# A change to a kernel

A Trainium2 kernel in raw Bass. Each change is traced through the code before it is run; then its result is given, and at the end why.

## The inputs

From the reference program:

~~~python
kernel_name = 'mk_cond_resid_d2_seqx_r4_108ae1'
~~~

The reference program's inputs, by name, type and shape:

~~~text
x: float32 [8, 256, 1024]
condB_coeff: float32 [8]
itok_B_6_15: int32 [8]
mask_Bx4096x4096_ik1: int32 [8, 1024, 1024]
L0_cond_W: float32 [1024, 1024]
L0_cond_b: float32 [1024]
L1_cond_base_weight: float32 [1024, 1024]
L1_cond_base_bias: float32 [1024]
L1_cond_lora_A_w: float32 [32, 16, 1024]
L1_cond_lora_B_w: float32 [32, 1024, 16]
~~~

## The kernel

This version passes the check below. Parts that the changes do not touch are left out, as marked.

~~~python
from contextlib import ExitStack
import concourse.bass as bass
from concourse import mybir
F32 = mybir.dt.float32
F32R = mybir.dt.float32r
I32 = mybir.dt.int32
ALU = mybir.AluOpType
ACT = mybir.ActivationFunctionType
P = 128
Q = 32
HALF = 512
def two_layer_kernel(nc, x, coeff, ids, mask, W0, b0, W1, b1, lora_a, lora_b, out):
    NB, S, D = x.shape
    NL, R, _ = lora_a.shape
    KT = D // P
    KH = KT // 2
    ST = S // P
    NS = NB * KT
    MS = 3
    WS = 2
    assert (NB, S, D, R) == (8, 256, 1024, 16) and NB * R == P
    X, Y, V, L, L1B, HB = 0, 1, 2, 3, 4, 6
    W0T = (6, 7)
    W1T = (1, 3, 7)
    BLOCKS = {"P1": "B11", "P2": "B21", "P3": "B22", "P4": "T4", "P5": "T1", "P6": "T2", "P7": "T3"}
    place = {}
    for name, first, tiles in (("B21", 0, 4), ("B11", 4, 3), ("B22", 7, 4), ("T3", 11, 3), ("T1", 14, 4), ("T2", 18, 4), ("T4", 22, 4)):
        for i in range(tiles):
            place[name, i] = first + i
    place["B11", 3] = place["B21", 3]
    place["T3", 3] = place["B22", 3]
    kept = ("B21", "B11", "B22", "T3")
    w1_order = (4, 5, 6, 7, 0, 1, 2, 3)
    W1S = 5
# ... lines 35 to 41 stand in the diff
        def sb(name, shape, dt=F32):
            return ctx.enter_context(nc.sbuf_tensor(name, shape, dt))
# ... lines 44 to 49 left out
        def over(name, tile, shape, dt=F32):
            return nc.alloc_sbuf_tensor_at(name, shape, dt, offset=wt_at + place[tile] * 4096)
        whi = sb("whi", [P, WS, KT, P], F32R)
        wm_at = nc.sbuf_base
# ... lines 54 to 59 stand in the diff
        xt = nc.alloc_sbuf_tensor_at("xt", [P, KT, 3, S], F32, offset=xbuf_at)
        xraw = sb("xraw", [P, P // Q, S])
        xrows = over("xrows", ("T3", 0), [P, ST, D])
        yab = sb("yab", [P, KH, 4, P], F32R)
        first_a = over("first_a", ("T4", 0), [P, KH, 2, P], F32R)
# ... lines 65 to 75 left out
        w1raw = [nc.alloc_sbuf_tensor_at(f"w1raw{s}", [P, KT, P], F32, offset=zst_at + s * 4096) for s in range(2)]
# ... lines 77 to 84 left out
        ident = sb("ident", [P, P])
# ... lines 86 to 89 left out
        id_row = sb("id_row", [1, NB], I32)
        ps = ctx.enter_context(nc.psum_tensor("ps", [P, 8, HALF], F32))
# ... lines 92 to 101 left out
        x_in = [sem(f"x_in{st}") for st in range(ST)]
        rows_in = [sem(f"rows_in{st}") for st in range(ST)]
# ... lines 104 to 117 left out
        ident_set = sem("ident_set")
# ... lines 119 to 126 left out
        rows_turned = sem("rows_turned")
        units_turned = sem("units_turned")
# ... lines 129 to 136 left out
        raw = {name: sem(f"raw_{name}") for name in ("B11", "B22", "T1", "T2", "T3", "T4_half", "T4")}
        tile_hi = {name: sem(f"hi_{name}") for name in BLOCKS.values()}
        tile_lo = {name: sem(f"lo_{name}") for name in BLOCKS.values()}
        x_turned = sem("x_turned")
        x_hi = sem("x_hi")
        x_lo = sem("x_lo")
# ... lines 143 to 145 left out
        l1_done = sem("l1_done")
# ... lines 147 to 163 left out
        def tile(name, i, part, batch=None):
            if i == KH - 1 and name in ("B11", "T3") and batch in (None, 0):
                return spare[:, 0 if name == "B11" else 1, part, :]
            return wt[:, place[name, i], part, :]
        def raw_tile(name, i):
            if i == KH - 1 and name in ("B11", "T3"):
                return spare_raw[:, 0 if name == "B11" else 1, 1, :]
            return wt_raw[:, place[name, i], 1, :]
        def wm_chunk(n):
            if MS <= n < KT:
                return first_wm[:, n - MS, :]
            return wm[:, n if n < KT else (n - KT) % MS, :]
        def wm_chunk_lo(n):
# ... lines 177 to 182 stand in the diff
        split = {"D": 1, "S2": 2, "S4": 3, "S1": 4}
        def sum_raw(name):
            rows = 0 if name == "S4" else 1
            cs = slice(0, KH) if name in ("D", "S2") else slice(KH, KT)
# ... lines 187 to 194 left out
        def _(sp):
            def load_mask(n):
                b, c = divmod(n, KT)
                if n >= KT:
                    sp.wait_ge(l1_done, (n - MS if n >= KT + MS else n - KT) + 1)
                src = mask[b].rearrange("(p k) o -> p k o", k=KT)[:, :, c * P:(c + 1) * P]
                dst = wm_chunk(n).bitcast(I32).rearrange("p (k o) -> p k o", k=KT)
# ... lines 202 to 215 stand in the diff
                s = w1_order.index(c)
                if s >= W1S:
                    sp.wait_ge(units_turned, w1_turned(w1_order[s - W1S], 1))
                elif s >= 2:
# ... lines 220 to 231 stand in the diff
            def move_bias():
                sp.wait_ge(consts_set, 1)
                sp.wait_ge(bias_hi, 1)
                sp.dma_start(bt[80:81, :].bitcast(F32), b1hi[:, :].bitcast(F32)).then_inc(bias_moved, 16)
                sp.wait_ge(bias_lo, 1)
                sp.dma_start(bt[81:82, :].bitcast(F32), b1lo[:, :].bitcast(F32)).then_inc(bias_moved, 16)
            def store_a():
                sp.wait_ge(a_lo, 2)
                sp.dma_start(a_parts.rearrange("e p f -> p e f"), xbuf[:, :, 0, :].bitcast(F32)).then_inc(a_stored, 16)
            def store_b():
                sp.wait_ge(b_hi, 2)
                sp.dma_start(b_parts[0].rearrange("p (k f) -> p k f", k=KT), xbuf[:, :, 0, P:2 * P].bitcast(F32)).then_inc(b_stored[0], 16)
# ... lines 244 to 255 left out
            def load_b11(b):
                sp.wait_ge(v_sum, 2 * (b - 1) + 1)
                if b == 1:
                    sp.wait_ge(tile_stored["B11"], 16)
                    sp.wait_ge(tile_stored["B21"], 16)
                    sp.wait_ge(raw["T4"], KH)
                load_tile("B11", first_in)
            def load_b21(b):
                sp.wait_ge(x_sum, 4 * b + 1)
                load_tile("B21", first_in)
            def load_t3(b):
                sp.wait_ge(y_sum, 2 * b)
                if b == 1:
                    sp.wait_ge(tile_stored["B22"], 16)
                    sp.wait_ge(tile_stored["T3"], 16)
                load_tile("T3", second_in)
            def load_b22(b):
                sp.wait_ge(x_sum, 4 * b + 3)
                load_tile("B22", second_in)
            def load_at(b):
                if b == 0:
                    sp.wait_ge(a_stored, 16)
                else:
                    sp.wait_ge(h_done, b)
                sp.dma_start(at[:, :, :, :].bitcast(F32), a_parts[b].rearrange("p (k t r) -> p k t r", k=KT, t=2)).then_inc(at_in, 16)
# ... lines 281 to 291 left out
            def store_z(b, q):
# ... lines 293 to 295 left out
                    sp.wait_ge(z_dve, 4 * b + (1, 4, 0, 3)[q])
# ... lines 297 to 351 stand in the diff
            load_b21(1)
            load_mask(17)
            store_tile("B22")
            store_z(0, 3)
            load_mask(18)
# ... lines 357 to 388 left out
        def _(pool):
# ... lines 390 to 397 left out
            def make_t2(i):
                pool.wait_ge(raw["T1"], i + 1)
                if i == 1:
                    pool.wait_ge(bias_moved, 32)
                nc.gpsimd.tensor_tensor(raw_tile("T2", i), raw_tile("B22", i), raw_tile("T1", i),
                                        ALU.subtract).then_inc(raw["T2"], 1)
            def make_t4(i):
                pool.wait_ge(tile_lo["B21"], i + 1)
# ... lines 406 to 408 left out
                half = raw_tile("T4", i)
                nc.gpsimd.tensor_tensor(half, tile("B21", i, 1).bitcast(F32), raw_tile("T2", i),
                                        ALU.subtract).then_inc(raw["T4_half"], 1)
                pool.wait_ge(raw["T4_half"], i + 1)
                nc.gpsimd.tensor_tensor(half, half, tile("B21", i, 0).bitcast(F32), ALU.add).then_inc(raw["T4"], 1)
            def pool_tile_lo(name, i):
                pool.wait_ge(tile_hi[name], i + 1)
                nc.gpsimd.tensor_tensor(tile(name, i, 1), raw_tile(name, i), tile(name, i, 0).bitcast(F32), ALU.subtract).then_inc(tile_lo[name], 1)
            def make_d(b):
                pool.wait_ge(y_made, KT * b + 4)
                nc.gpsimd.tensor_tensor(sum_raw("D"), sum_raw("D"), yraw[:, 0:KH, 0:P], ALU.subtract).then_inc(s_made, 1)
            def make_sums(b):
                pool.wait_ge(y_made, KT * b + 8)
                pool.wait_ge(s_lo, 4 * b + split["D"])
                nc.gpsimd.tensor_tensor(sum_raw("S2"), sum_raw("D"), yraw[:, KH:KT, P:2 * P], ALU.add).then_inc(s_made, 1)
                pool.wait_ge(s_made, 4 * b + made["S2"])
                pool.wait_ge(y_lo, KT * b + 8)
                nc.gpsimd.tensor_tensor(sum_raw("S1"), sum_raw("S2"), yraw[:, 0:KH, 0:P], ALU.add).then_inc(s_made, 1)
                nc.gpsimd.tensor_tensor(sum_raw("S4"), sum_raw("S4"), sum_raw("S2"), ALU.subtract).then_inc(s_made, 1)
            nc.gpsimd.memset(ident[:, :], 0.0).then_inc(ident_set, 1)
# ... lines 429 to 448 left out
            eye_w1(7)
# ... lines 450 to 459 stand in the diff
            nc.gpsimd.tensor_copy(xt[:, :, 0, 0:P].rearrange("p o (b r) -> p o b r", b=NB),
# ... lines 461 to 465 left out
                pool_tile_lo("B22", i)
# ... lines 467 to 471 left out
        def _(act):
            def copy_w0(c, h):
# ... lines 474 to 494 stand in the diff
            def half_y(n):
                b, c = divmod(n, KT)
                act.wait_ge(l1_done, n + 1)
                if n == 0:
                    act.wait_ge(b0_moved, 1)
                if b > 0 and c < KH:
                    act.wait_ge(s_made, 4 * (b - 1) + made["S4"])
                    act.wait_ge(s_lo, 4 * (b - 1) + split["S2"])
                elif b > 0:
                    act.wait_ge(s_lo, 4 * (b - 1) + split["S1"])
                nc.scalar.activation(yraw[:, c, :], ps[:, l1_bank(n), S:2 * S], ACT.Identity, bias=b0col[:, c:c + 1]).then_inc(y_half, 1)
            def y_parts_hi(n):
                b, c = divmod(n, KT)
                act.wait_ge(y_made, n + 1)
                if c < KH:
# ... lines 510 to 513 left out
                    nc.scalar.activation(dst, yraw[:, c, 0:P], ACT.Copy).then_inc(y_hi, 1)
                else:
                    if b > 0:
                        act.wait_ge(x_sum, 4 * b + 1)
                    nc.scalar.activation(yab[:, c - KH, 0:2, :], yraw[:, c, :].rearrange("p (s m) -> p s m", s=2), ACT.Copy).then_inc(y_hi, 1)
            def sum_hi(name, b):
# ... lines 520 to 524 left out
                elif name == "S4":
                    act.wait_ge(x_sum, 4 * b + 2)
                elif name == "S1":
                    act.wait_ge(x_sum, 4 * b + 3)
                nc.scalar.activation(sum_part(name, 0), sum_raw(name), ACT.Copy).then_inc(s_hi, 1)
            def tile_first_hi(i):
                act.wait_ge(units_turned, w1_turned(KH + i, 0))
                nc.scalar.activation(tile("B21", i, 0), ps[:, W1T[(w1_turned(KH + i, 0) - 1) % 3], :], ACT.Copy).then_inc(tile_hi["B21"], 1)
            def copy_raw(name, i):
                c, h = (i, 0) if name == "B11" else (KH + i, 1)
                u = w1_turned(c, h)
                act.wait_ge(units_turned, u)
                nc.scalar.activation(raw_tile(name, i), ps[:, W1T[(u - 1) % 3], :], ACT.Copy).then_inc(raw[name], 1)
            def block_hi(name, i):
                act.wait_ge(raw[name], i + 1)
                nc.scalar.activation(tile(name, i, 0), raw_tile(name, i), ACT.Copy).then_inc(tile_hi[name], 1)
            def a_parts_hi(h):
                act.wait_ge(a_turned, h + 1)
                dst = xbuf[:, :, 0, :].rearrange("p e (k t r) -> p k e t r", k=KT, t=2)[:, 4 * h:4 * h + 4, :, 0, :]
                nc.scalar.activation(dst, ps[:, (X, V)[h], :].rearrange("p (k e r) -> p k e r", k=4, e=NB), ACT.Copy).then_inc(a_hi, 1)
            def b_parts_hi(h):
                act.wait_ge(b_turned, h + 1)
                nc.scalar.activation(b_view(0)[:, 4 * h:4 * h + 4, :, :], ps[:, (7, L)[h], :].rearrange("p (o k m) -> p o k m", o=4, k=KT),
                                     ACT.Copy).then_inc(b_hi, 1)
            def h_parts_hi(b):
# ... lines 550 to 554 left out
                nc.scalar.activation(ht[0:2 * R, :], ps[0:2 * R, HB, 0:S], ACT.Copy).then_inc(h_hi, 1)
                nc.scalar.activation(ht[64:64 + R, :], ps[0:R, HB, S:2 * S], ACT.Copy).then_inc(h_hi, 1)
                act.wait_ge(h_hi, 3 * b + 1)
                nc.scalar.activation(ht[96:96 + R, :], ht[0:R, :].bitcast(F32), ACT.Copy).then_inc(h_hi, 1)
            def read_x(b, i):
# ... lines 560 to 563 left out
                elif i < 2:
                    act.wait_ge(tile_stored["B11"], 16)
                else:
                    act.wait_ge(tile_stored["T3"], 16)
                nc.scalar.activation(zst[:, q, :], ps[:, X, :], ACT.Copy).then_inc(z_act, 1)
            act.dma_start(cs_col[:, :], coeff.rearrange("(b e) -> b e", e=1)).then_inc(coeff_in, 16)
# ... lines 570 to 603 stand in the diff
            a_parts_hi(1)
# ... lines 605 to 660 stand in the diff
                if c == 1:
# ... lines 662 to 669 stand in the diff
                    sum_hi("S4", a)
                if c == 3:
                    sum_hi("S1", a)
                if c == 5:
                    sum_hi("D", b)
# ... lines 675 to 677 left out
                if c == 6:
                    read_x(b, 0)
                    y_parts_hi(n - 2)
                    y_parts_hi(n - 1)
                if c == 7 and b + 1 < NB:
                    rows_hi(b + 1, 0)
# ... lines 684 to 689 stand in the diff
            read_x(b, 1)
            sum_hi("S4", b)
            read_x(b, 2)
            sum_hi("S1", b)
            read_x(b, 3)
# ... lines 695 to 701 stand in the diff
                if b >= 2:
                    dve.wait_ge(l1_done, KT * (b - 1))
                nc.vector.transpose(xt[:, :, lo_half(b), st * P:(st + 1) * P].rearrange("p k (n q) -> p n k q", q=Q),
                                    xraw[:, :, :].rearrange("p n (i k) -> p n k i", k=KT)).then_inc(x_turned, 1)
            def rows_lo(b, g):
# ... lines 707 to 716 stand in the diff
                dve.wait_ge(mask_in[c], 16 * (b + 1))
                if b == 0:
                    dve.wait_ge(w0_copied, 2 * (c + 1))
                chunk = wm_chunk(n)
                nc.vector.scalar_tensor_tensor(chunk, chunk.bitcast(I32), cs_twice[:, b:b + 1], w0t[:, c, :, :].rearrange("p k o -> p (k o)"),
                                               ALU.mult, ALU.add).then_inc(w_made, 1)
            def chunk_lo(n):
# ... lines 724 to 730 stand in the diff
                row = yraw[:, n % KT, :]
                nc.vector.tensor_tensor(row, ps[:, l1_bank(n), 0:S], row, ALU.add).then_inc(y_made, 1)
            def y_parts_lo(n):
                b, c = divmod(n, KT)
                dve.wait_ge(y_hi, n + 1)
                if c < KH:
                    hi, lo = (first_a[:, c, t, :] if b == 0 else yab[:, c, 2 * t, :] for t in range(2))
                    nc.vector.tensor_tensor(lo, yraw[:, c, 0:P], hi.bitcast(F32), ALU.subtract).then_inc(y_lo, 1)
                else:
                    nc.vector.tensor_tensor(yab[:, c - KH, 2:4, :], yraw[:, c, :].rearrange("p (s m) -> p s m", s=2),
                                            yab[:, c - KH, 0:2, :].bitcast(F32), ALU.subtract).then_inc(y_lo, 1)
            def sum_lo(name, b):
                dve.wait_ge(s_hi, 4 * b + split[name])
                nc.vector.tensor_tensor(sum_part(name, 1), sum_raw(name), sum_part(name, 0).bitcast(F32), ALU.subtract).then_inc(s_lo, 1)
            def tile_first_lo(i):
                dve.wait_ge(tile_hi["B21"], i + 1)
                nc.vector.tensor_tensor(tile("B21", i, 1), ps[:, W1T[(w1_turned(KH + i, 0) - 1) % 3], :], tile("B21", i, 0).bitcast(F32),
                                        ALU.subtract).then_inc(tile_lo["B21"], 1)
            def make_t1(i):
                u = w1_turned(i, 1)
                dve.wait_ge(units_turned, u)
                dve.wait_ge(raw["B11"], i + 1)
                nc.vector.tensor_tensor(raw_tile("T1", i), ps[:, W1T[(u - 1) % 3], :], raw_tile("B11", i),
                                        ALU.subtract).then_inc(raw["T1"], 1)
            def make_t3(i):
                u = w1_turned(i, 1)
                dve.wait_ge(raw["B22"], i + 1)
                if i == 2:
                    dve.wait_ge(bias_moved, 32)
                nc.vector.tensor_tensor(raw_tile("T3", i), ps[:, W1T[(u - 1) % 3], :], raw_tile("B22", i),
                                        ALU.subtract).then_inc(raw["T3"], 1)
            def block_lo(name, i):
                dve.wait_ge(tile_hi[name], i + 1)
                if name == "B11":
                    dve.wait_ge(raw["T1"], i + 1)
                elif name == "T1":
                    dve.wait_ge(raw["T2"], i + 1)
                elif name == "T2":
                    dve.wait_ge(raw["T4_half"], i + 1)
                nc.vector.tensor_tensor(tile(name, i, 1), raw_tile(name, i), tile(name, i, 0).bitcast(F32), ALU.subtract).then_inc(tile_lo[name], 1)
# ... lines 771 to 780 left out
            def h_parts_lo(b):
                dve.wait_ge(h_hi, 3 * b + 2)
                nc.vector.tensor_tensor(ht[32:32 + 2 * R, :], ps[0:2 * R, HB, 0:S], ht[0:2 * R, :].bitcast(F32),
                                        ALU.subtract).then_inc(h_lo, 1)
# ... lines 785 to 792 left out
            def sum_c22(b):
                dve.wait_ge(l_sum, b + 1)
                dve.wait_ge(z_dve, 4 * b + 2)
                nc.vector.tensor_tensor(zst[:, 3, :], ps[:, L, :], zst[:, 3, :], ALU.add).then_inc(z_dve, 1)
# ... lines 797 to 801 left out
            nc.vector.tensor_scalar(cs_rows[:, :], ht[0:NB, 0:P].bitcast(F32), cs_col[:, 0:1], None, ALU.mult).then_inc(coeff_spread, 1)
            dve.wait_ge(coeff_turned, 1)
            nc.vector.tensor_scalar(cs_twice[:, :], ps[:, L1B + 1, 0:NB], 2.0, None, ALU.mult).then_inc(coeff_made, 1)
# ... lines 805 to 838 stand in the diff
            make_w(10)
            chunk_lo(10)
            make_t1(0)
            make_t3(0)
            block_lo("B11", 0)
# ... lines 844 to 940 stand in the diff
            sum_c12(b - 1)
            sum_lo("S2", b)
            h_parts_lo(b)
# ... lines 944 to 950 left out
        def _(pe):
            def turn_w0(c, h):
# ... lines 953 to 955 left out
                slab = w0raw[c][:, :].rearrange("p (j k) -> p k j", k=KT)
# ... lines 957 to 964 stand in the diff
                op.then_inc(rows_turned, 1)
            def turn_w1(c):
                s = w1_order.index(c)
                pe.wait_ge(w1_eyed, s + 1)
                for h in range(2):
                    u = w1_turned(c, h)
                    if u > 3:
                        last, half = w1_order[(u - 4) // 2], (u - 4) % 2
                        if last >= KH and half == 0:
                            pe.wait_ge(tile_lo["B21"], last - KH + 1)
                        elif last >= KH:
                            pe.wait_ge(raw["B22"], last - KH + 1)
                        elif half == 0:
                            pe.wait_ge(raw["B11"], last + 1)
                        else:
                            pe.wait_ge(raw["T3"], last + 1)
                    for m in range(4):
                        op = nc.tensor.transpose(ps[:, W1T[(u - 1) % 3], m * P:(m + 1) * P], w1raw[s % W1S][:, 4 * h + m, :], ident[:, :])
                    op.then_inc(units_turned, 1)
            def turn_a():
                pe.wait_ge(a_in, 16 * NB)
                for h in range(2):
                    for m in range(4):
                        op = nc.tensor.transpose(ps[:, (X, V)[h], m * P:(m + 1) * P], araw[:, (4 * h + m) * P:(4 * h + m + 1) * P], ident[:, :])
                    op.then_inc(a_turned, 1)
            def turn_b():
                pe.wait_ge(b_sorted, 1)
                pe.wait_ge(raw["T3"], KH)
# ... lines 993 to 996 left out
            def layer1(n, ks):
                b, c = divmod(n, KT)
                bank = l1_bank(n)
                lo = wm_chunk_lo(n).rearrange("p (k o) -> p k o", k=KT)
                both = slice(0, 2) if b % 2 == 0 else slice(1, 3)
# ... lines 1002 to 1008 left out
                for k in ks:
                    if n == 0 and k % KH == 0:
# ... lines 1011 to 1017 stand in the diff
                if ks[-1] == KT - 1:
                    op.then_inc(l1_done, 1)
            def adapter_h(b):
# ... lines 1021 to 1031 left out
            def adapter_h_rest(b):
                pe.wait_ge(s_lo, 4 * b + split["D"])
# ... lines 1034 to 1043 left out
            def product(name, b):
                bank = {"P2": V, "P5": Y, "P3": Y}.get(name, X)
# ... lines 1046 to 1089 left out
                    nc.tensor.matmul(ps[:, bank, :], hi, t_hi, start=(i == 0 and name in ("P1", "P2", "P5")), stop=False, skip_group_check=True)
# ... lines 1091 to 1098 left out
            def finish(b, q):
                st, oh = divmod(q, 2)
# ... lines 1101 to 1108 left out
                bank, signal = ((V, v_sum), (Y, y_sum), (X, x_sum), (L, l_sum))[q]
# ... lines 1110 to 1113 left out
            turn_w0(0, 1)
            pe.wait_ge(coeff_spread, 1)
# ... lines 1116 to 1122 stand in the diff
            pe.wait_ge(coeff_made, 2)
            nc.tensor.transpose(ps[:, L1B + 1, 0:KT], b0row[:, :], ident[0:KT, 0:KT]).then_inc(b0_turned, 1)
            for n in range(0, KT):
# ... lines 1126 to 1166 stand in the diff
            for n in range(2 * KT, NS):
                b, c = divmod(n, KT)
                a = b - 1
                layer1(n, range(0, 8))
# ... lines 1171 to 1223 left out
~~~

## The check

Each version is built for the chip and then run in the instruction-level simulator with its race detector on. The run must end, and the outputs must be finite and agree with the reference within bounds. A version can fail by a data race, a semaphore race, a deadlock, NaN or inf, wrong values, a read of memory that it has not written, or a refusal by the build. The simulator fills memory that was never written with NaN and refuses most reads of bytes that still belong to an earlier tile.

## Change 1, to the kernel above

~~~diff
--- before.py
+++ after.py
@@ -35,7 +35,7 @@
     def w1_turned(c, h):
         return 2 * w1_order.index(c) + h + 1
     def x_split(b, g):
-        return 4 + 2 * (b - 1) + g + 1
+        return 4 * b + 2 * g + 2 if b < 2 else 8 + 2 * (b - 2) + g + 1
     def l1_bank(n):
         return L1B + n % 2
     with ExitStack() as ctx:
@@ -54,6 +54,7 @@
         wm = sb("wm", [P, MS, D])
         wm_lo = nc.alloc_sbuf_tensor_at("wm_lo", [P, MS, D], F32R, offset=wm_at)
         first_wm = over("first_wm", ("T1", 0), [P, 5, D])
+        first_whi = over("first_whi", ("T2", 2), [P, 2, KT, P], F32R)
         first_wm_lo = over("first_wm_lo", ("T1", 0), [P, 5, D], F32R)
         xbuf_at = nc.sbuf_base
         xbuf = sb("xbuf", [P, KT, 3, S], F32R)
@@ -177,6 +178,10 @@
             if MS <= n < KT:
                 return first_wm_lo[:, n - MS, :]
             return wm_lo[:, n if n < KT else (n - KT) % MS, :]
+        def whi_chunk(n):
+            if n < KT and n % 4 >= WS:
+                return first_whi[:, n % 4 - WS, :, :]
+            return whi[:, n % 4 if n < KT else n % WS, :, :]
         def lo_half(b):
             return 0 if b % 2 == 0 else 2
         made = {"D": 1, "S2": 2, "S1": 3, "S4": 4}
@@ -202,14 +207,18 @@
                 sp.dma_start(dst, src).then_inc(mask_in[c], 16)
             def load_rows(b, st):
                 if st == 1:
-                    sp.wait_ge(x_turned, 2 * (b - 1) + 1)
+                    sp.wait_ge(x_turned, 2 * (b - 2) + 1)
                 elif b == 2:
                     sp.wait_ge(b_stored[1], 16)
                 elif b > 2:
-                    sp.wait_ge(x_turned, 2 * (b - 1))
+                    sp.wait_ge(x_turned, 2 * (b - 2))
                 for a in range(4):
                     src = x[b, st * P:(st + 1) * P, a * S:(a + 1) * S].rearrange("(n q) f -> q n f", q=Q)
                     sp.dma_start(xraw[a * Q:(a + 1) * Q, :, :], src).then_inc(x_in[st], 16)
+            def load_first_rows(b, st):
+                if b == 1:
+                    sp.wait_ge(rows_turned, 2 * st + 2)
+                sp.dma_start(xrows[:, st, :], x[b, st * P:(st + 1) * P, :]).then_inc(rows_in[st], 16)
             def load_w0(c):
                 sp.dma_start(w0raw[c][:, :], W0[c * P:(c + 1) * P, :]).then_inc(w0_in[c], 16)
             def load_w1(c):
@@ -220,12 +229,13 @@
                     sp.wait_ge(w0_turned, 2 * (s + 3 + 1))
                 src = W1.rearrange("(m p) k -> p m k", p=P)[:, :, c * P:(c + 1) * P]
                 sp.dma_start(w1raw[s % W1S][:, :, :], src).then_inc(w1_in[c], 16)
+            def read_names(adapters):
+                return [sp.value_load(id_row[0:1, e:e + 1], min_val=0, max_val=NL - 1) for e in adapters]
             def load_a():
                 for e in range(NB):
                     src = lora_a[bass.ds(names[e], 1)].rearrange("e r d -> (e r) d")
                     sp.dma_start(araw[e * R:(e + 1) * R, :], src).then_inc(a_in, 16)
             def load_b():
-                sp.wait_ge(x_turned, 2)
                 for e in range(NB):
                     src = lora_b[bass.ds(names[e], 1)].rearrange("e (p o) r -> (e p) (o r)", p=P)
                     sp.dma_start(xraw[:, e // 2, e % 2 * P:(e % 2 + 1) * P], src).then_inc(b_in, 16)
@@ -297,55 +307,60 @@
                 st, oh = divmod(q, 2)
                 sp.dma_start(out[b, st * P:(st + 1) * P, oh * HALF:(oh + 1) * HALF], zst[:, q, :]).then_inc(z_stored[q], 16)
             load_w0(0)
-            sp.dma_start(xrows[:, 0, :], x[0, 0:P, :]).then_inc(rows_in[0], 16)
+            load_first_rows(0, 0)
             load_mask(0)
-            sp.dma_start(xrows[:, 1, :], x[0, P:2 * P, :]).then_inc(rows_in[1], 16)
+            load_first_rows(0, 1)
             sp.dma_start(b0row[:, :], b0.rearrange("(c p) -> c p", p=P)).then_inc(b0_in, 16)
             load_w0(1)
             load_mask(1)
             load_w0(2)
             load_mask(2)
+            load_w0(3)
+            load_mask(3)
             sp.dma_start(b1raw[:, :], b1.rearrange("(e o) -> e o", e=1)).then_inc(b1_in, 16)
-            for c in range(3, 6):
-                load_w0(c)
-                load_mask(c)
+            load_w0(4)
+            load_mask(4)
             sp.wait_ge(ids_in, 16)
-            names = [sp.value_load(id_row[0:1, e:e + 1], min_val=0, max_val=NL - 1) for e in range(NB)]
-            load_rows(1, 0)
-            for c in range(6, KT):
-                load_w0(c)
-                load_mask(c)
+            names = read_names(range(0, 4))
+            load_w0(5)
+            load_mask(5)
+            names += read_names(range(4, NB))
+            load_w0(6)
+            load_mask(6)
+            load_w0(7)
+            load_mask(7)
+            load_first_rows(1, 0)
+            load_first_rows(1, 1)
+            load_mask(8)
             load_w1(4)
-            load_mask(8)
-            load_rows(1, 1)
             load_w1(5)
+            load_mask(9)
             load_w1(6)
-            load_mask(9)
             load_w1(7)
             load_a()
             load_w1(0)
+            load_mask(10)
             load_w1(1)
-            load_mask(10)
             load_w1(2)
             load_w1(3)
-            move_bias()
             store_a()
             load_at(0)
+            load_mask(11)
             load_b()
-            load_mask(11)
+            move_bias()
             store_tile("B21")
+            load_mask(12)
             store_tile("B11")
-            load_mask(12)
+            load_mask(13)
             store_tile("T3")
             store_b()
             load_bt(0)
             load_rows(2, 0)
-            load_mask(13)
-            load_rows(2, 1)
             load_mask(14)
             load_at(1)
+            load_mask(15)
             load_b11(1)
-            load_mask(15)
+            load_rows(2, 1)
             store_z(0, 2)
             load_mask(16)
             store_z(0, 0)
@@ -450,10 +465,10 @@
             eye_w1(0)
             eye_w1(1)
             make_t2(0)
+            make_t2(1)
             eye_w1(2)
-            make_t2(1)
+            make_t2(2)
             eye_w1(3)
-            make_t2(2)
             make_t2(3)
             pool.wait_ge(b_in, 16 * NB)
             pool.wait_ge(a_stored, 16)
@@ -474,21 +489,25 @@
                 act.wait_ge(w0_turned, 2 * c + h + 1)
                 nc.scalar.activation(w0t[:, c, 4 * h:4 * h + 4, :], ps[:, W0T[h], :].rearrange("p (t o) -> p t o", t=4),
                                      ACT.Copy).then_inc(w0_copied, 1)
-            def first_rows_hi(st, g):
-                act.wait_ge(rows_turned, 2 * st + g + 1)
+            def first_rows_hi(b, st, g):
+                act.wait_ge(rows_turned, 4 * b + 2 * st + g + 1)
+                if b == 1:
+                    act.wait_ge(l1_done, KT)
                 nc.scalar.activation(xbuf[:, g * KH:(g + 1) * KH, 1, st * P:(st + 1) * P],
                                      ps[:, 2 * st + g, :].rearrange("p (k m) -> p k m", k=KH), ACT.Copy).then_inc(x_hi, 1)
             def chunk_hi(n):
                 act.wait_ge(w_made, n + 1)
                 if n == 0:
                     act.wait_ge(coeff_made, 2)
-                if n >= WS:
+                if n >= KT + WS:
                     act.wait_ge(l1_done, n - WS + 1)
+                elif n >= 4:
+                    act.wait_ge(l1_done, n - 4 + 1)
                 b = n // KT
-                nc.scalar.activation(whi[:, n % WS, :, :], wm_chunk(n).rearrange("p (k o) -> p k o", k=KT),
+                nc.scalar.activation(whi_chunk(n), wm_chunk(n).rearrange("p (k o) -> p k o", k=KT),
                                      ACT.Identity, bias=cs_minus[:, b:b + 1]).then_inc(w_hi, 1)
             def rows_hi(b, g):
-                act.wait_ge(x_turned, 2 * b)
+                act.wait_ge(x_turned, 2 * (b - 1))
                 act.wait_ge(l1_done, KT * b)
                 k = slice(g * KH, (g + 1) * KH)
                 nc.scalar.activation(xbuf[:, k, 1, :], xt[:, k, lo_half(b), :], ACT.Copy).then_inc(x_hi, 1)
@@ -570,34 +589,36 @@
             act.dma_start(id_row[:, :], ids.rearrange("(e b) -> e b", e=1)).then_inc(ids_in, 16)
             copy_w0(0, 0)
             copy_w0(0, 1)
-            first_rows_hi(0, 0)
-            first_rows_hi(0, 1)
+            first_rows_hi(0, 0, 0)
+            first_rows_hi(0, 0, 1)
             chunk_hi(0)
-            first_rows_hi(1, 0)
-            first_rows_hi(1, 1)
+            first_rows_hi(0, 1, 0)
+            first_rows_hi(0, 1, 1)
             copy_w0(1, 0)
             copy_w0(1, 1)
             for n in range(0, KT):
-                chunk_hi(n + 1)
                 if n + 2 < KT:
                     copy_w0(n + 2, 0)
                     copy_w0(n + 2, 1)
+                chunk_hi(n + 1)
                 half_y(n)
                 if n == KT - 1:
-                    rows_hi(1, 0)
-                    rows_hi(1, 1)
+                    for g in range(2):
+                        for st in range(ST):
+                            first_rows_hi(1, st, g)
                 y_parts_hi(n)
-                if n == 6:
+                if n == 5:
                     sum_hi("D", 0)
             tile_first_hi(0)
             copy_raw("B22", 0)
             chunk_hi(9)
             sum_hi("S2", 0)
+            half_y(8)
             tile_first_hi(1)
             copy_raw("B22", 1)
-            half_y(8)
             tile_first_hi(2)
             copy_raw("B22", 2)
+            half_y(9)
             tile_first_hi(3)
             copy_raw("B22", 3)
             a_parts_hi(0)
@@ -605,56 +626,60 @@
             chunk_hi(10)
             copy_raw("B11", 0)
             block_hi("B11", 0)
+            half_y(10)
             copy_raw("B11", 1)
             block_hi("B11", 1)
-            half_y(9)
+            h_parts_hi(0)
+            y_parts_hi(8)
+            y_parts_hi(9)
             copy_raw("B11", 2)
             block_hi("B11", 2)
+            chunk_hi(11)
+            y_parts_hi(10)
+            block_hi("T2", 0)
             copy_raw("B11", 3)
             block_hi("B11", 3)
-            for i in range(KH):
-                block_hi("T2", i)
-            h_parts_hi(0)
+            half_y(11)
+            block_hi("T2", 1)
+            block_hi("T2", 2)
+            chunk_hi(12)
+            y_parts_hi(11)
+            block_hi("T2", 3)
             read_x(0, 0)
-            chunk_hi(11)
-            y_parts_hi(8)
-            y_parts_hi(9)
             for i in range(KH):
                 block_hi("T3", i)
-            half_y(10)
-            y_parts_hi(10)
+            chunk_hi(13)
             read_x(0, 1)
-            chunk_hi(12)
-            for i in range(KH):
-                block_hi("T4", i)
+            sum_hi("S4", 0)
             b_parts_hi(0)
             b_parts_hi(1)
-            half_y(11)
-            y_parts_hi(11)
-            read_x(0, 2)
-            sum_hi("S4", 0)
-            chunk_hi(13)
+            block_hi("T4", 0)
+            block_hi("T4", 1)
             sum_hi("S1", 0)
             half_y(12)
+            read_x(0, 2)
+            half_y(13)
+            block_hi("T4", 2)
+            block_hi("T4", 3)
+            chunk_hi(14)
             for i in range(KH):
                 block_hi("T1", i)
+            half_y(14)
+            chunk_hi(15)
             read_x(0, 3)
-            chunk_hi(14)
-            half_y(13)
             for i in range(KH):
                 block_hi("B22", i)
-            sum_hi("D", 1)
-            y_parts_hi(12)
-            y_parts_hi(13)
-            chunk_hi(15)
-            half_y(14)
-            y_parts_hi(14)
-            read_x(1, 0)
-            chunk_hi(16)
             half_y(15)
             rows_hi(2, 0)
             rows_hi(2, 1)
+            chunk_hi(16)
+            y_parts_hi(12)
+            y_parts_hi(13)
+            y_parts_hi(14)
             y_parts_hi(15)
+            sum_hi("D", 1)
+            read_x(1, 0)
+            chunk_hi(17)
             for n in range(2 * KT, NS):
                 b, c = divmod(n, KT)
                 a = b - 1
@@ -662,8 +687,6 @@
                     y_parts_hi(n - 1)
                 if c in (2, 3, 4):
                     read_x(a, c - 1)
-                if n + 1 < NS:
-                    chunk_hi(n + 1)
                 if c == 0:
                     sum_hi("S2", a)
                 if c == 2:
@@ -684,6 +707,8 @@
                     rows_hi(b + 1, 1)
                 if c not in (0, 4, 5):
                     y_parts_hi(n)
+                if n + 2 < NS:
+                    chunk_hi(n + 2)
             b = NB - 1
             sum_hi("S2", b)
             h_parts_hi(b)
@@ -695,7 +720,7 @@
         @block.vector
         def _(dve):
             def turn_rows(b, st):
-                dve.wait_ge(x_in[st], 64 * b)
+                dve.wait_ge(x_in[st], 64 * (b - 1))
                 if b == 2:
                     for part in range(2):
                         dve.wait_ge(b_stored[part], 16)
@@ -707,10 +732,10 @@
                 dve.wait_ge(x_hi, x_split(b, g))
                 k = slice(g * KH, (g + 1) * KH)
                 nc.vector.tensor_tensor(xbuf[:, k, lo_half(b), :], xt[:, k, lo_half(b), :], xbuf[:, k, 1, :].bitcast(F32), ALU.subtract).then_inc(x_lo, 1)
-            def first_rows_lo(st, g):
-                dve.wait_ge(x_hi, 2 * st + g + 1)
+            def first_rows_lo(b, st, g):
+                dve.wait_ge(x_hi, 2 * st + g + 1 if b == 0 else 4 + 2 * g + st + 1)
                 k = slice(g * KH, (g + 1) * KH)
-                nc.vector.tensor_tensor(xbuf[:, k, 0, st * P:(st + 1) * P], ps[:, 2 * st + g, :].rearrange("p (k m) -> p k m", k=KH),
+                nc.vector.tensor_tensor(xbuf[:, k, lo_half(b), st * P:(st + 1) * P], ps[:, 2 * st + g, :].rearrange("p (k m) -> p k m", k=KH),
                                         xbuf[:, k, 1, st * P:(st + 1) * P].bitcast(F32), ALU.subtract).then_inc(x_lo, 1)
             def make_w(n):
                 b, c = divmod(n, KT)
@@ -724,7 +749,7 @@
                 dve.wait_ge(w_hi, n + 1)
                 b = n // KT
                 nc.vector.scalar_tensor_tensor(wm_chunk_lo(n), wm_chunk(n), cs_minus[:, b:b + 1],
-                                               whi[:, n % WS, :, :].bitcast(F32).rearrange("p k o -> p (k o)"),
+                                               whi_chunk(n).bitcast(F32).rearrange("p k o -> p (k o)"),
                                                ALU.add, ALU.subtract).then_inc(w_lo, 1)
             def make_y(n):
                 dve.wait_ge(y_half, n + 1)
@@ -805,34 +830,34 @@
             nc.vector.tensor_scalar(cs_minus[:, :], ps[:, L1B + 1, 0:NB], -1.0, None, ALU.mult).then_inc(coeff_made, 1)
             dve.wait_ge(coeff_made, 2)
             make_w(0)
-            first_rows_lo(0, 0)
-            first_rows_lo(0, 1)
+            first_rows_lo(0, 0, 0)
+            first_rows_lo(0, 0, 1)
             chunk_lo(0)
-            first_rows_lo(1, 0)
-            first_rows_lo(1, 1)
+            first_rows_lo(0, 1, 0)
+            make_w(1)
+            first_rows_lo(0, 1, 1)
             dve.wait_ge(b0_turned, 1)
             nc.vector.tensor_copy(b0col[:, :], ps[:, L1B + 1, 0:KT]).then_inc(b0_moved, 1)
             for n in range(0, KT):
-                if n == 7:
-                    turn_rows(1, 1)
-                make_w(n + 1)
+                if n + 2 < KT + 1:
+                    make_w(n + 2)
                 chunk_lo(n + 1)
                 make_y(n)
                 if n == KT - 1:
-                    rows_lo(1, 0)
-                    rows_lo(1, 1)
+                    for g in range(2):
+                        for st in range(ST):
+                            first_rows_lo(1, st, g)
                 y_parts_lo(n)
                 if n == 5:
-                    turn_rows(1, 0)
-                if n == 6:
                     sum_lo("D", 0)
             make_w(9)
             tile_first_lo(0)
             chunk_lo(9)
             sum_lo("S2", 0)
+            make_y(8)
             tile_first_lo(1)
-            make_y(8)
             tile_first_lo(2)
+            make_y(9)
             tile_first_lo(3)
             a_parts_lo(0)
             a_parts_lo(1)
@@ -844,97 +869,96 @@
             make_t1(1)
             make_t3(1)
             block_lo("B11", 1)
-            make_y(9)
+            make_y(10)
+            h_parts_lo(0)
+            make_w(11)
+            y_parts_lo(8)
+            y_parts_lo(9)
             make_t1(2)
             make_t3(2)
             block_lo("B11", 2)
+            chunk_lo(11)
+            y_parts_lo(10)
             make_t1(3)
             make_t3(3)
             block_lo("B11", 3)
-            h_parts_lo(0)
-            make_w(11)
-            chunk_lo(11)
-            y_parts_lo(8)
-            y_parts_lo(9)
-            for i in range(KH):
-                block_lo("T2", i)
-            make_y(10)
-            y_parts_lo(10)
+            make_y(11)
             make_w(12)
+            block_lo("T2", 0)
+            block_lo("T2", 1)
+            block_lo("T2", 2)
+            chunk_lo(12)
+            y_parts_lo(11)
+            block_lo("T2", 3)
+            make_w(13)
             for i in range(KH):
                 block_lo("T3", i)
-            chunk_lo(12)
+            chunk_lo(13)
+            sum_lo("S4", 0)
             b_parts_lo(0)
             b_parts_lo(1)
-            make_y(11)
-            y_parts_lo(11)
+            make_w(14)
+            sum_lo("S1", 0)
+            make_y(12)
+            make_y(13)
             for i in range(KH):
                 block_lo("T4", i)
-            make_w(13)
-            sum_lo("S4", 0)
-            chunk_lo(13)
-            sum_lo("S1", 0)
-            make_y(12)
-            turn_rows(2, 0)
+            chunk_lo(14)
             for i in range(KH):
                 block_lo("T1", i)
-            make_w(14)
-            chunk_lo(14)
-            make_y(13)
+            make_w(15)
             sum_c11(0)
-            sum_lo("D", 1)
+            make_y(14)
+            turn_rows(2, 0)
+            chunk_lo(15)
+            make_w(16)
             sum_u3_p5(0)
+            sum_c22(0)
+            make_y(15)
+            turn_rows(2, 1)
+            rows_lo(2, 0)
+            rows_lo(2, 1)
+            chunk_lo(16)
             y_parts_lo(12)
             y_parts_lo(13)
-            make_w(15)
-            chunk_lo(15)
-            make_y(14)
             y_parts_lo(14)
-            sum_c22(0)
-            make_w(16)
-            turn_rows(2, 1)
-            chunk_lo(16)
-            make_y(15)
-            rows_lo(2, 0)
-            rows_lo(2, 1)
             y_parts_lo(15)
+            make_w(17)
+            sum_lo("D", 1)
             for n in range(2 * KT, NS):
                 b, c = divmod(n, KT)
                 a = b - 1
                 if c == 1:
                     y_parts_lo(n - 1)
                 if n + 1 < NS:
-                    make_w(n + 1)
+                    chunk_lo(n + 1)
                 if c == 0:
                     sum_c12(a - 1)
                     sum_lo("S2", a)
                 if c == 2:
                     sum_c11(a)
+                    sum_lo("S4", a)
+                if c == 3:
+                    sum_lo("S1", a)
                 if c == 4 and b + 1 < NB:
                     turn_rows(b + 1, 1)
                 if c == 5:
                     sum_u3_p5(a)
-                if n + 1 < NS:
-                    chunk_lo(n + 1)
-                if c == 2:
-                    sum_lo("S4", a)
-                if c == 3:
-                    sum_lo("S1", a)
-                if c == 5:
                     sum_lo("D", b)
-                if c == 6:
-                    sum_c22(a)
                 make_y(n)
                 if c == 0:
                     h_parts_lo(a)
-                if c == 6:
-                    y_parts_lo(n - 2)
-                    y_parts_lo(n - 1)
                 if c == 7 and b + 1 < NB:
                     rows_lo(b + 1, 0)
                     rows_lo(b + 1, 1)
+                if c == 6:
+                    sum_c22(a)
+                    y_parts_lo(n - 2)
+                    y_parts_lo(n - 1)
                 if c not in (0, 4, 5):
                     y_parts_lo(n)
+                if n + 2 < NS:
+                    make_w(n + 2)
                 if c == 1 and b + 1 < NB:
                     turn_rows(b + 1, 0)
             b = NB - 1
@@ -957,8 +981,10 @@
                 for m in range(4):
                     op = nc.tensor.transpose(ps[:, W0T[h], m * P:(m + 1) * P], slab[:, 4 * h + m, :], ident[:, :])
                 op.then_inc(w0_turned, 1)
-            def turn_first_rows(st, g):
-                pe.wait_ge(rows_in[st], 16)
+            def turn_first_rows(b, st, g):
+                pe.wait_ge(rows_in[st], 16 * (b + 1))
+                if b == 1:
+                    pe.wait_ge(x_lo, 2 * st + g + 1)
                 rows = xrows[:, st, :].rearrange("p (j k) -> p k j", k=KT)
                 for m in range(4):
                     op = nc.tensor.transpose(ps[:, 2 * st + g, m * P:(m + 1) * P], rows[:, 4 * g + m, :], ident[:, :])
@@ -1011,7 +1037,7 @@
                         pe.wait_ge(x_lo, 3 + k // KH)
                     elif c == 0 and k % KH == 0:
                         pe.wait_ge(x_lo, x_split(b, k // KH))
-                    nc.tensor.matmul(ps[:, bank, :], whi[:, n % WS, k, :], xbuf[:, k, both, :],
+                    nc.tensor.matmul(ps[:, bank, :], whi_chunk(n)[:, k, :], xbuf[:, k, both, :],
                                      start=(k == 0), stop=False, skip_group_check=True)
                     op = nc.tensor.matmul(ps[:, bank, his], lo[:, k, :], xbuf[:, k, 1, :],
                                           start=False, stop=(k == KT - 1), skip_group_check=True)
@@ -1116,7 +1142,7 @@
             nc.tensor.transpose(ps[:, L1B + 1, 0:NB], cs_rows[:, :], ident[0:NB, 0:NB]).then_inc(coeff_turned, 1)
             for st in range(ST):
                 for g in range(2):
-                    turn_first_rows(st, g)
+                    turn_first_rows(0, st, g)
             turn_w0(1, 0)
             turn_w0(1, 1)
             pe.wait_ge(b0_in, 16)
@@ -1126,41 +1152,43 @@
                 if n + 2 < KT:
                     layer1(n, range(0, 2))
                     turn_w0(n + 2, 0)
-                    layer1(n, range(2, 4))
                     turn_w0(n + 2, 1)
-                    layer1(n, range(4, 8))
+                    layer1(n, range(2, 8))
                 else:
                     layer1(n, range(0, 8))
+            for st in range(ST):
+                for g in range(2):
+                    turn_first_rows(1, st, g)
             turn_w1(4)
+            layer1(8, range(0, 8))
             turn_w1(5)
-            layer1(8, range(0, 8))
             turn_w1(6)
+            layer1(9, range(0, 8))
             turn_w1(7)
             turn_a()
-            layer1(9, range(0, 8))
+            product("P2", 0)
+            layer1(10, range(0, 8))
             turn_w1(0)
-            product("P2", 0)
             turn_w1(1)
-            turn_w1(2)
-            turn_w1(3)
             adapter_h(0)
             adapter_h_rest(0)
+            turn_w1(2)
+            layer1(11, range(0, 8))
+            turn_w1(3)
             product("P1", 0)
-            layer1(10, range(0, 8))
             product("P6", 0)
-            layer1(11, range(0, 8))
+            layer1(12, range(0, 8))
             turn_b()
             product("P7", 0)
-            layer1(12, range(0, 8))
+            layer1(13, range(0, 8))
             product("P4", 0)
             finish(0, 2)
             finish(0, 0)
+            layer1(14, range(0, 8))
+            adapter_h(1)
+            product("P1", 1)
             product("P5", 0)
             finish(0, 3)
-            layer1(13, range(0, 8))
-            adapter_h(1)
-            product("P1", 1)
-            layer1(14, range(0, 8))
             layer1(15, range(0, 8))
             product("P3", 0)
             finish(0, 1)
~~~

### Trace

1. Hunks in order.
- `x_split`: batch 1 now counts four increments.
- New `first_whi` over tile ("T2", 2); `whi_chunk` picks it for n = 2, 3, 6, 7.
- `load_rows` waits shift to `b - 2`; new `load_first_rows` into `xrows`, `rows_in`.
- `read_names`; `load_b` loses `x_turned >= 2`; SP order reshuffled.
- Pool: `make_t2` and `eye_w1` reordered.
- ACT: `first_rows_hi(b, ...)`, `chunk_hi` waits, `rows_hi` wait; program reordered.
- DVE: `turn_rows` wait, `first_rows_lo(b, ...)`, `whi_chunk`; program reordered.
- PE: `turn_first_rows(b, ...)` into banks 0 to 3; program reordered.

2. Counts. x_hi and x_lo: batch 0 gives 1 to 4. Batch 1 runs g outer: (st0,g0)=5, (st1,g0)=6, (st0,g1)=7, (st1,g1)=8, matching `4 + 2*g + st + 1`. `x_split(1,0)=6`, `x_split(1,1)=8`, `x_split(2,0)=9`, `x_split(7,1)=20`: consistent. `x_turned` starts at batch 2: `rows_hi(2)` waits 2, `load_rows(2,1)` waits 1, `load_rows(3,0)` waits 2, `load_rows(7,1)` waits 11. `x_in` is 64 at b=2. `rows_in` reaches 32 only after `rows_turned >= 2*st+2`, so 16 is unambiguous. The counts agree.

3. `first_whi` placement. T2 tile 2 is place 20, two 4096-byte units per tile by `[2, HALF]` fp32, so one tile is 4096 bytes. `first_wm` starts at 14 with 5×4096 bytes: places 14 to 18. `first_whi` takes 8192 bytes: places 20, 21. `first_a` starts at 22. No overlap. Slots: n=2,6 share slot 0, n=3,7 slot 1; `chunk_hi(6)` waits `l1_done >= 3`. n=8 uses whi slot 0, last read by layer1(4): the `elif` waits 5. n=9 waits 6 (layer1(5)); n=10 waits 9. Does `chunk_lo(n-4)` finish first? layer1 reads `lo`, its wait lies in lines left out. `make_t2(2)` overwrites place 20 after `raw["T1"] >= 3`, which follows `units_turned` for `turn_w1(2)`, behind layer1(7) on PE. Closed.

4. Banks 0 to 3 for batch 1. PE waits `x_lo >= 2*st+g+1`, the last reader of the batch-0 contents (`first_rows_lo` follows `x_hi`). Closed for the write. Next writers: `turn_w1(4)` has u=1, bank `W1T[0]=1`, and u=2, bank 3. For u ≤ 3 the printed code has no wait except `pe.wait_ge(w1_eyed, s + 1)`. PE order is now `turn_first_rows(1, ...)` ×4, then `turn_w1(4)`, then `layer1(8)`. Bank 1 holds (st0,g1), bank 3 holds (st1,g1); ACT and DVE read them at x_hi 7, 8 and x_lo 7, 8. What orders `turn_w1(4)` after those reads?

5. Candidates. `w1_eyed >= 1` comes from Pool's `eye_w1(4)`, whose body is left out and untouched by the diff. It follows `w1_in[4]`, from `load_w1(4)`. With s=0 the printed `load_w1` branches (`s >= W1S`, `s >= 2`) do not apply. On SP before it: `load_first_rows(1, st)` waits `rows_turned >= 4` at most, batch 0; `load_mask(8)` waits `l1_done >= 1`. `w1raw[0]` lies at `zst_at`. None of these passes through x_hi ≥ 7 or x_lo ≥ 7. In the old code the last use of banks 1 and 3 was batch 0, and layer1(0) waited `x_lo >= 4` on PE ahead of `turn_w1(4)`. In the new code the PE wait `x_lo >= x_split(1, 1) = 8` sits inside layer1(8), after `turn_w1(4)`. The top of `turn_w1` (`def`, `s = ...`, `pe.wait_ge(w1_eyed...)`) is printed whole and has no x_lo wait.

6. Could the unprinted `eye_w1` hold it? The line before Pool's hunk and `eye_w1` itself are unchanged, so any `x_lo` wait there would carry the old numbering, where batch 1 ended at 6; bank 3 needs 8. A wait through `x_split(1, 1)` would follow the new numbering, but the old code had no PSUM reason for it, as batch 1 went through `xraw`. The deciding lines are left out; the printed lines show no order.

7. Timing. ACT runs `first_rows_hi(1, ...)` after `half_y(7)`, waiting `l1_done >= 8` and `rows_turned` 5, 7, 6, 8. PE issues 16 transposes, then straight away four transposes into bank 1 if `w1_eyed >= 1`. ACT reads bank 1 third in its sequence, DVE later still. `load_w1(4)` was issued long before, while layer1(1..7) ran, so W1 rows are likely in place. PE then overwrites bank 1 and bank 3 while or before ACT and DVE read them. The Trainium skill, "PSUM — Partial Sum Buffer", states that matmuls write PSUM in issue order and that nothing stalls a write against another engine's read of the same bank: a semaphore must guard it. `rows_turned` orders the reads after the first write only. This is an unordered write after read, present on every schedule.

8. Deadlock before that point? SP's `load_first_rows(1,0)` waits `rows_turned >= 2`, met early. PE's `rows_in[st] >= 32` depends on SP passing `load_w0(7)`, `load_mask(7)`, which have no waits. ACT loop now does `copy_w0(n+2)` before `chunk_hi(n+1)`: `copy_w0(2,0)` waits `w0_turned >= 5`; PE runs `layer1(0, 0..1)`, needing `chunk_hi(0)` and x_lo 3, then `turn_w0(2,0)`, `turn_w0(2,1)`. DVE runs `make_w(1)` (needs `w0_copied >= 4`) before `first_rows_lo(0,1,1)`; `turn_w0(1, ·)` precedes layer1 on PE, and ACT's copies follow `first_rows_hi`, which need no DVE step after `make_w(0)`. Trip n=0: `make_w(2)` needs `w0_copied >= 6`, supplied by ACT with no DVE step after `first_rows_lo(0, 1, 0)`. Trip n=6: `make_w(8)` needs mask 8, `l1_done >= 1`. It writes `wm[0]`, read as lo by layer1(0), covered through the mask load. No cycle in the printed lines.

9. Remaining places. xbuf slot 1 for batch 1: `l1_done >= KT` protects layer1(7)'s reads. xbuf slot 2 (`lo_half(1)`): first written here, read by layer1(8) after x_lo 6 and 8. `load_b` without `x_turned`: `xraw` has no earlier user now, and `load_rows(2,0)` follows `b_stored[1]`. `xrows` over T3 tiles (places 11, 12): `make_t3` follows `units_turned`, behind the batch-1 transposes on PE. `turn_a` into banks X and V comes after layer1(8), so after x_lo 8. `sum_hi("D", 0)` at n=5 needs `make_d(0)`, `y_made >= 4`, available. The later reorderings lie past the finding and are not traced in full.

10. Weighing. The first fault met is the write of `turn_w1(4)` into banks 1 and 3, with no printed chain from ACT's and DVE's batch-1 reads of those banks. It is independent of schedule and precedes all later reordered work. The remaining doubt is the unprinted `eye_w1`. The forecast is a data race on PSUM.

Verdict before the run: it fails with a data race (chance of passing: 14 in 100).

### Result

The version failed with a data race.

~~~text
PsumBankConflict: PSUM bank conflict (core 0): Activation READ(ps) and the earlier PE WRITE(ps) both use PSUM bank 1, partitions 0-31, and nothing orders them: the earlier instruction is PE instruction #230 and engine Activation is only synchronized with PE instructions through #222.
Prior Instruction I-2982 :  PE Matmult out=[dt.float32@ps_set+896:[[4096, 128], [1, 128]]] in=[dt.float32@ident_set:[[128, 128], [1, 128]], dt.float32@w1raw0_69_set+384:[[1024, 128], [1, 128]]] start_tensor_calc=True stop_tensor_calc=True is_transpose=True tile_size=(128, 128) tile_position=(0, 0)  update:S[units_turned]++1
Current Instruction I-902 : ACT Activation wait:S[l1_done]>=8 out=[dt.float32r@xbuf_set+3328:[[6144, 128], [768, 4], [1, 128]]] in=[dt.float32@ps_set+512:[[4096, 128], [1, 512]], 0, 1, 0] func=ActivationFunctionType.Copy  update:S[x_hi]++1
~~~

## Trying a fix

Steps 4 to 7 found it. I-2982 is the last bank-1 transpose of `turn_w1(4)`; I-902 is `first_rows_hi(1, 0, 1)`, synchronized through #222. The repair needs `x_lo` at 8 before `turn_w1(4)`, covering ACT and DVE reads of banks 1 and 3.

~~~diff
--- before.py
+++ after.py
@@ -1160,4 +1160,5 @@
                 for g in range(2):
                     turn_first_rows(1, st, g)
+            pe.wait_ge(x_lo, x_split(1, 1))
             turn_w1(4)
             layer1(8, range(0, 8))
~~~

`x_split(1, 1)` is 8, reached only after all four batch-1 splits; DVE first waits for `x_hi` 8, so both engines' reads precede the write. Those splits need `layer1(7)` and `turn_first_rows(1, ...)`, both ahead on PE, and chunk 8, so the wait closes no printed cycle. Banks 0 and 2 follow `layer1(8)`, behind the same count. The long reordering afterwards, with its left-out waits, is the larger risk. Chance of passing: 66 in 100.

The patched version passed the check.

The patched version passed in the simulator and was not run on a chip. One wait removes the reported race, and no later fault showed, so it cures the fault. It gives up the overlap of `turn_w1(4)` with batch 1's splits, and holds bank 1 until 8, though that bank's last reader is at 7. The reordered later products passed only as part of the whole.

## Why change 1 failed

The rule comes from the Trainium skill, "PSUM — Partial Sum Buffer": two engines on one bank × quadrant need a semaphore, since the hardware does not stall. Before the change banks 1 and 3 held only batch 0's rows at this point, and layer1(0)'s wait `x_lo >= 4` preceded `turn_w1(4)` on PE.

Results on a chip could be wrong too (not run): rows may be overwritten before they are read, or the accesses may collide and raise an error.

The trace in hindsight. Steps 4 and 5 decided it. Step 3 holds a false phrase, "two 4096-byte units per tile": `over` steps `place[tile] * 4096`, one unit per tile, as the step's own place numbers assume. The message settles step 6's doubt: the unprinted `eye_w1` does not order the write after ACT's batch-1 read of bank 1. The message names bank 1 and ACT; bank 3 and DVE's reads were not reported. Step 3's `chunk_lo(n-4)` question and step 6 rested on left-out lines. The patched version's pass shows that the reordering left untraced in step 9 held in that run.

To carry over. When a change gives a PSUM bank a new, later tenant, find the next write to that bank, here PE's, and check that the writing engine has first waited, directly or through a chain of waits, for the last read of the tenant by each other engine. First uses in a bank rotation, which skip the reuse wait, need this check most.
